# Conditioned residual matrix products over eight batches in seven-product form

A Trainium2 kernel in raw Bass, and a series of changes to it. Each change is traced through the code, then its result is given.

The kernel multiplies eight batches of activations by weights that are built per batch from a shared base and a low-rank conditioned term. Plain batches use direct products, while batches in `FAST` use the seven products of `STEPS`, whose operands t1 to t4 and s1 to s4 are sums and differences of quarters. The scalar engine copies each operand's high part into the rings `xs` and `qs`, the vector engine subtracts it to form the low part, and the tensor engine accumulates three products per pair in PSUM banks. Quarters of x are loaded by the sync queue into six raw buffers that `comes_free` hands from batch to batch, and accumulating DMAs from gpsimd form some of the sums in place. Counting semaphores such as `x_hi`, `x_lo`, `x_stepped`, `tile_done` and `bank_free` order the engines.

## The inputs

The reference program's inputs, by name, type and shape:

~~~text
x: float32 [8, 1024, 512]
cond_1024: float32 [8, 512]
L0_cond_base_layer: float32 [512, 512]
L0_cond_w1: float32 [512, 512]
L0_cond_b1: float32 [512]
L0_cond_w2: float32 [512, 8192]
L0_cond_b2: float32 [8192]
L0_cond_ln_g: float32 [512]
L0_cond_ln_b: float32 [512]
L1_cond_weight: float32 [512, 512]
~~~

## The kernel

This version passes the check below. Parts that the changes do not touch are left out, as marked.

~~~python
from contextlib import ExitStack
import concourse.bass as bass
from concourse import mybir
ALU = mybir.AluOpType
ACT = mybir.ActivationFunctionType
F32 = mybir.dt.float32
F32R = mybir.dt.float32r
P = 128
B = 8
T = 1024
D = 512
RANK = 8
KC = D // P
HALVES = 2
TH = T // HALVES
UNITS = 16
STORED = 5
BANKS = 4
RTMP = 2
LN_EPS = 1e-5
D_EPS = 1e-8
YS_SCALE = float(D) ** -0.5
STREAMS = 7
PAIRS = 4
RAW = 6
X_RING = 4
Q_RING = 8
FAST = (1, 3, 4, 5, 6, 7)
STEPS = (("a11", "b11", 0, True), ("a12", "b21", 2, True), ("s2", "t2", 0, False), ("s3", "t3", 2, True),
         ("s1", "t1", 0, False), ("s4", "b22", 0, False), ("a22", "t4", 2, False))
X_QUARTER = {"b11": (0, 0), "b21": (0, 1), "b12": (1, 0), "b22": (1, 1)}
X_LAST = {(0, 0): "t1", (0, 1): "t4", (1, 0): "t3", (1, 1): "b22", "sum": "t2"}
X_HOME = {"b11": (0, 0), "b21": (0, 1), "b22": (1, 1), "t1": (0, 0), "t3": (1, 0), "t4": (0, 1), "t2": "sum"}
X_LOADS = (((1, 0), (0, 0), (0, 1), (1, 1)), ((0, 0), (0, 1), (1, 0), (1, 1)))
Q_HOME = {"a11": (0, 0), "a12": (0, 1), "a22": (1, 1), "s2": (0, 0), "s3": (1, 0), "s4": (0, 1), "s1": "sum"}
ORDER = (1, 3, 0, 5, 6, 7)
NO = {b: i for i, b in enumerate(ORDER)}
FIRST = 3
PAIR = (2, 4)
PAIR_SLOT = {"b11": 0, "b21": 1, "t2": 2, "t3": 3, "t1": 4, "b22": 0, "t4": 1}
PAIR_T = ("b11", "b21", "t2", "t1", "t3", "b22", "t4")
PAIR_S = ("s1", "s3", "s2", "s4")
LATE_AT = {(3, 4): (5, 0), (3, 5): (5, 1), (3, 6): (5, 2), (4, 0): (5, 3), (4, 4): (6, 0), (4, 5): (6, 1),
           (4, 6): (6, 2), (5, 0): (6, 3), (5, 5): (7, 0), (5, 6): (7, 1), (6, 0): (7, 2), (6, 1): (7, 3)}
W2_AFTER = {(1, 2): 7, ("pair", 1): 5, ("pair", 4): 4}
W2_HOME = (0, 1, 2, 3, 4, 5, 6, 0, 1, 2, 3, 4, 0, 1, 2, 3)
def cond_residual_kernel(nc, xT, condp, w0T, w0n, w1n, wm, w2u, b2q, out):
    ctx = ExitStack()
    with ctx:
        def sb(name, shape, dt=F32):
            return ctx.enter_context(nc.sbuf_tensor(name, shape, dt))
        def sem(name):
            return ctx.enter_context(nc.semaphore(name))
# ... lines 54 to 84 left out
        d_row = nc.dram_tensor("d_row", (P, KC), F32).ap()
# ... lines 86 to 97 left out
        def w0_quarter(i, j):
            return w0raw[:, 2 * j:2 * j + 2, 2 * P * i:2 * P * i + 2 * P]
        s_raw = {"s1": s1_raw, "s3": w0_quarter(1, 0), "s2": w0_quarter(0, 0), "s4": w0_quarter(0, 1)}
        def w1_part(i, j, k):
            return w1s[:, 2 * i + k, 2 * P * j:2 * P * j + 2 * P]
        def pair_block(o, j):
            return base[:, PAIR[0] - 1:PAIR[1]:PAIR[1] - PAIR[0], o, 2 * P * j:2 * P * j + 2 * P]
# ... lines 105 to 108 left out
        tiles = [ctx.enter_context(nc.psum_tensor(f"tile{i}", [P, D], F32)) for i in range(BANKS)]
        acc2 = ctx.enter_context(nc.psum_tensor("acc2", [P, D], F32))
        spare = ctx.enter_context(nc.psum_tensor("spare", [P, D], F32))
        aux = [ctx.enter_context(nc.psum_tensor(f"aux{i}", [P, D], F32)) for i in range(2)]
# ... lines 113 to 175 left out
        p_lo = sem("p_lo")
        x_hi = sem("x_hi")
        x_lo = sem("x_lo")
        x_stepped = sem("x_stepped")
        t3_added = sem("t3_added")
        t1_added = sem("t1_added")
        t4_added = sem("t4_added")
        dts_turned = sem("dts_turned")
        q_stepped = sem("q_stepped")
        block_out = sem("block_out")
        s_stepped = sem("s_stepped")
        s_hi = sem("s_hi")
        s_lo = sem("s_lo")
# ... lines 189 to 196 left out
        EARLY = FIRST * KC
# ... lines 198 to 200 left out
        for b in range(B):
# ... lines 202 to 226 left out
                    q_used.append(n_tile + HALVES * KC)
                n_tile += HALVES * KC
            n_act += HALVES * KC
            if b in FAST:
                b12, b11, b21, t2, b22, left = comes_free
                homes = {(1, 0): b12, (0, 0): b11, (0, 1): b21, "sum": t2, (1, 1): b22}
                comes_free = [left, b12, b11, t2, b22, b21]
            else:
                homes = {(h, cp): comes_free[2 * h + cp] for h in range(HALVES) for cp in range(2)}
                comes_free = comes_free[4:] + comes_free[:4]
            for home, at in homes.items():
                raw_at[b, home], raw_after[b, home] = at, had[at]
                had[at] = x_op[b, ("t4" if home == "sum" else X_LAST[home]) if b in FAST else home] + 1
                if home != "sum":
                    loads[at] += 1
                    raw_loads[b, home] = loads[at]
        def x_raw(b, home):
            return raw[raw_at[b, home]]
        def raw_loaded(engine, b, home):
            engine.wait_ge(x_loaded[raw_at[b, home]], 16 * raw_loads[b, home])
        def x_slot(b, x):
            return xs[:, x_op[b, x] % X_RING]
        def q_slot(b, q):
            return qs[:, q_op[b, q] % Q_RING]
        def q_raw(b, home):
            if home == "sum":
                return q_sum[:]
            i, j = home
            return base[:, (b - 1) % STORED, 2 * j:2 * j + 2, 2 * P * i:2 * P * i + 2 * P]
        def late_fast(b):
            return KC * len([f for f in FAST if STORED <= f <= b])
        def keep(b, cc):
            return (b - 1) * KC + cc + 1
# ... lines 260 to 270 left out
        def _(sp):
            def load_w2(unit):
                at = W2_HOME[unit]
                if at in W2_HOME[:unit]:
                    sp.wait_ge(acc2_steps, max(u for u in range(unit) if W2_HOME[u] == at) + 1)
                elif at == 5:
                    sp.wait_ge(h_turned, 1)
                elif at == 6:
                    sp.wait_ge(h_done, 1)
                sp.dma_start(streams[at], w2u[unit]).then_inc(w2_loaded[at], 16)
            def load_x(b, h, cp):
                at = raw_at[b, (h, cp)]
                if raw_after[b, (h, cp)]:
                    sp.wait_ge(x_lo, raw_after[b, (h, cp)])
                else:
                    sp.wait_ge(acc2_steps, UNITS)
                sp.dma_start(raw[at], xT[b, h, cp]).then_inc(x_loaded[at], 16)
            sp.dma_start(cond_prm[:], condp).then_inc(cond_loaded, 16)
            sp.dma_start(w1s[:, 0], w1n[:, 0]).then_inc(w1_loaded[0], 16)
            sp.dma_start(w1s[:, 1], w1n[:, 1]).then_inc(w1_loaded[1], 16)
            sp.dma_start(w0raw[:, 1], w0T[:, 1]).then_inc(w0_loaded[1], 16)
            for kc in range(2, KC):
                sp.dma_start(w1s[:, kc], w1n[:, kc]).then_inc(w1_loaded[kc], 16)
            for kc in range(2, KC):
                sp.dma_start(w0raw[:, kc], w0T[:, kc]).then_inc(w0_loaded[kc], 16)
            sp.dma_start(wms, wm).then_inc(wm_loaded, 16)
            for unit in range(UNITS):
                load_w2(unit)
            sp.wait_ge(mask_ready, 1)
            sp.dma_start(b2s, b2q).then_inc(b2_loaded, 16)
            sp.wait_ge(t_lo, len(PAIR_T))
            sp.dma_start(w0nat, w0n).then_inc(w0n_loaded, 16)
            def store_block(b, name, slot):
                h, oh = int(name[2]) - 1, int(name[1]) - 1
                sp.wait_ge(block_out, dve_no[b, name, 1])
                sp.dma_start(out[b, h, oh], pairs[:, slot]).then_inc(stored[slot], 16)
            for b in range(B):
                quarters = X_LOADS[b not in FAST]
                if b - 2 in FAST and b - 1 in FAST:
                    store_block(b - 2, "c21", 1)
                load_x(b, *quarters[0])
                load_x(b, *quarters[1])
                if b - 1 in FAST:
                    store_block(b - 1, "c11", 0)
                elif b - 2 in FAST:
                    store_block(b - 2, "c21", 1)
                load_x(b, *quarters[2])
                load_x(b, *quarters[3])
                if b - 1 in FAST:
                    store_block(b - 1, "c22", 2)
            if B - 2 in FAST:
                store_block(B - 2, "c21", 1)
            if B - 1 in FAST:
                store_block(B - 1, "c11", 0)
                store_block(B - 1, "c22", 2)
                for m in range(2):
                    sp.wait_ge(block_out, dve_no[B - 1, "c21", m])
                    sp.dma_start(out[B - 1, 0, 1, :, m:m + 1], pairs[:, 1, m:m + 1]).then_inc(stored[1], 16)
            for i in range(PAIRS):
                sp.wait_ge(stored[i], 16 * (B + (i == (1 if B - 1 in FAST else PAIRS - 1))))
        @block.gpsimd
        def _(pool):
            nc.gpsimd.memset(ones[:], 1.0).then_inc(pool_step, 1)
            nc.gpsimd.memset(base[:, 1, 2, 0:2 * P], 0.0).then_inc(pool_step, 1)
            nc.gpsimd.memset(sel3, 0.0).then_inc(pool_step, 1)
            nc.gpsimd.memset(eye4[:], 0.0).then_inc(pool_step, 1)
            pool.wait_ge(pool_step, 4)
            nc.gpsimd.affine_select(out=ident[:], in_=ones[:], compare_op=ALU.is_equal, fill=0.0, base=0,
                                    pattern=[[-1, P]], channel_multiplier=1).then_inc(consts_ready, 1)
            nc.gpsimd.affine_select(out=sel3, in_=sel3, compare_op=ALU.not_equal, fill=1.0, base=0,
                                    pattern=[[-4, 32], [-1, 4]], channel_multiplier=1).then_inc(consts_ready, 1)
            nc.gpsimd.affine_select(out=eye4[:], in_=eye4[:], compare_op=ALU.not_equal, fill=1.0, base=0,
                                    pattern=[[-1, 4], [1, 4]], channel_multiplier=0).then_inc(consts_ready, 1)
            pool.wait_ge(consts_ready, 3)
            for c in range(2):
                for g in range(2):
                    for q in range(2):
                        src = ident[:, q * 64:(q + 1) * 64].rearrange("p (r b) -> p r b", b=B)[:, :, 4 * g:4 * g + 4]
                        dst = perm[:, 2 * c + g].rearrange("p (u v r b) -> p u v r b", u=2, v=2, b=4)
                        for i in range(2):
                            at = dst[:, q, i] if c else dst[:, i, q]
                            nc.gpsimd.tensor_copy(at, src).then_inc(perm_ready, 1)
            def add_t3(b):
                raw_loaded(pool, b, (1, 0))
                nc.gpsimd.dma_start(x_raw(b, (1, 0)), xT[b, 1, 1], accum_op=ALU.add).then_inc(t3_added, 16)
            def add_t1(b):
                pool.wait_ge(x_lo, x_op[b, "b11"] + 1)
                pool.wait_ge(x_stepped, FAST.index(b) + 1)
                nc.gpsimd.dma_start(x_raw(b, (0, 0)), xT[b, 1, 0], accum_op=ALU.add).then_inc(t1_added, 16)
            def add_t4(b):
                pool.wait_ge(x_lo, x_op[b, "b21"] + 1)
                pool.wait_ge(x_stepped, FAST.index(b) + 1)
                nc.gpsimd.dma_start(x_raw(b, (0, 1)), x_raw(b, "sum"), accum_op=ALU.add).then_inc(t4_added, 16)
            def masked(b):
                if b < 4:
                    pool.wait_ge(squared, 1)
                else:
                    pool.wait_ge(squared, 2)
                if b == 2:
                    pool.wait_ge(tile_done, EARLY)
                elif b > 2:
                    pool.wait_ge(ac_done, keep(b - 2, KC - 1))
                nc.gpsimd.tensor_scalar(amk[:, b % 2], asq[:, b // 4].bitcast(F32), mask[:, 0, b % 4:b % 4 + 1], None,
                                        ALU.mult).then_inc(amk_ready, 1)
            pool.wait_ge(mask_ready, 1)
            masked(0)
            masked(1)
            masked(2)
            add_t3(1)
            masked(3)
            add_t1(1)
            add_t4(1)
            masked(4)
            add_t3(3)
            masked(5)
            add_t1(3)
            add_t4(3)
            masked(6)
            add_t3(4)
            add_t1(4)
            add_t4(4)
            add_t3(5)
            masked(7)
            add_t1(5)
            add_t4(5)
            add_t3(6)
            add_t1(6)
            add_t4(6)
            add_t3(7)
            add_t1(7)
            add_t4(7)
        @block.scalar
        def _(act):
            nc.scalar.dma_start(w0raw[:, 0], w0T[:, 0]).then_inc(w0_loaded[0], 16)
            act.wait_ge(pool_step, 1)
            nc.scalar.activation(lns[:, 15, 0:1], ones[:, 0:1], ACT.Sqrt)
            def w0_high(kc):
                act.wait_ge(w0_eyed, kc + 1)
                nc.scalar.copy(w0s[:, 0, kc], w0raw[:, kc]).then_inc(w0_hi, 1)
            def r_high(b, kc):
                act.wait_ge(r_eyed, b * KC + kc + 1)
                rs_free(act, b, kc)
                nc.scalar.copy(rs[:, kc, 0], rtmp[:, kc % RTMP]).then_inc(r_hi, 1)
# ... lines 414 to 460 left out
            def t_high(x):
                nc.scalar.copy(pair_t(x)[:, 0], pair_raw[x]).then_inc(t_hi, 1)
            def pair_evacuate(name, j, oh, h):
                for m in range(2):
                    act.wait_ge(pair_done, 2 * j + m + 1)
                    nc.scalar.copy(pair_block(2 * oh + m, h),
                                   tiles[m][:].rearrange("p (g n) -> p g n", g=2)).then_inc(pair_copied, 1)
# ... lines 468 to 494 left out
            pair_evacuate("b", 2, 1, 0)
            r_high(2, 2)
            r_high(2, 3)
            pair_evacuate("c", 4, 1, 1)
            def x_high(b, x):
                home = X_HOME[x] if b in FAST else x
                if b in FAST and x == "t2":
                    act.wait_ge(x_stepped, FAST.index(b) + 1)
                elif b in FAST and x[0] == "t":
                    act.wait_ge({"t1": t1_added, "t3": t3_added, "t4": t4_added}[x], 16 * (FAST.index(b) + 1))
                else:
                    raw_loaded(act, b, home)
                if x_op[b, x] >= X_RING:
                    act.wait_ge(tile_done, x_used[x_op[b, x] - X_RING])
                nc.scalar.copy(x_slot(b, x)[:, 0], x_raw(b, home)).then_inc(x_hi, 1)
            def squared_rows(to, g, bank, n):
                act.wait_ge(perm_done, n)
                nc.scalar.copy(to[:, g], bank[:]).then_inc(squared, 1)
            def q_high(b, q):
                if b == 0:
                    act.wait_ge(tile_done, EARLY - KC + q + 1)
                    src = tiles[q][:]
                elif b in FAST:
                    if Q_HOME[q] == "sum" or q[0] == "s":
                        act.wait_ge(q_stepped, 4 * FAST.index(b) + {"s1": 1, "s3": 2, "s2": 3, "s4": 4}[q])
                    elif b < STORED:
                        act.wait_ge(p_summed, keep(b, KC - 1))
                    else:
                        act.wait_ge(late_kept, late_fast(b) - (2 if q == "a11" else 0))
                    src = q_raw(b, Q_HOME[q])
                else:
                    act.wait_ge(p_summed, keep(b, q))
                    src = base[:, b - 1, q, :]
                if q_op[b, q] >= Q_RING:
                    act.wait_ge(tile_done, q_used[q_op[b, q] - Q_RING])
                to = q_slot(b, q)[:, 0]
                if b in FAST:
                    to = to.rearrange("p (k n) -> p k n", k=2)
                nc.scalar.copy(to, src).then_inc(p_hi, 1)
            def r_scaled_ahead(b, kc):
                act.wait_ge(r_lo, NO[b] * KC + kc + 1 - RTMP)
                nc.scalar.activation(rtmp[:, kc % RTMP], w1s[:, kc], ACT.Copy,
                                     scale=ys[:, b, kc:kc + 1]).then_inc(r_scaled, 1)
# ... lines 538 to 555 left out
            for cc in range(KC):
                q_high(0, cc)
            def evacuate_out(b, h, o):
                slot = 2 * h + o // 2
                act.wait_ge(tile_done, tile_no[b, h, o])
# ... lines 561 to 569 left out
            def evacuate_block(b, name, j, slot, oh):
                for m in range(2):
                    act.wait_ge(tile_done, tile_no[b, j, m])
                    if m == 0:
                        act.wait_ge(stored[slot], 16 * b)
                    o = 2 * oh + m
                    by = dts_neg if name in ("c", "c12") else dts
                    nc.scalar.activation(pairs[:, slot, m], tiles[m][:], ACT.Copy,
                                         scale=by[:, b, o:o + 1]).then_inc(bank_free, 1)
            def keep_late(b, j):
                if (b, j) in LATE_AT:
                    n, cc = LATE_AT[b, j]
                    act.wait_ge(ac_done, keep(n, cc))
                    nc.scalar.copy(base[:, (n - 1) % STORED, cc], ranks[cc][:]).then_inc(late_kept, 1)
            def plain_batch(b):
                n = b + 1
                x_high(b, (1, 0))
                if b > 0:
                    r_high(NO[STORED], 0)
                    r_high(NO[STORED], 1)
                evacuate_out(b, 0, 0)
                x_high(b, (1, 1))
                if b > 0:
                    r_scaled_ahead(STORED, 2)
                    r_scaled_ahead(STORED, 3)
                evacuate_out(b, 0, 1)
                if b > 0:
                    r_high(NO[STORED], 2)
                    r_high(NO[STORED], 3)
                evacuate_out(b, 0, 2)
                evacuate_out(b, 0, 3)
                q_high(n, "a11")
                q_high(n, "a12")
                x_high(n, "b11")
                evacuate_out(b, 1, 0)
                x_high(n, "b21")
                evacuate_out(b, 1, 1)
                q_high(n, "s2")
                q_high(n, "s3")
                evacuate_out(b, 1, 2)
                evacuate_out(b, 1, 3)
            def store_last_quarter(b):
                act.wait_ge(bank_free, act_no[b, "c12", 1])
                nc.scalar.dma_start(out[b, 1, 0], pairs[:, 3]).then_inc(stored[3], 16)
            def fast_batch(b):
                n = b + 1
                late = n + 1 if STORED <= n < B - 1 else None
                keep_late(b - 1, 6)
                if b - 1 not in FAST:
                    x_high(b, "t2")
                    q_high(b, "s1")
                evacuate_block(b, "a", 0, 0, 0)
                x_high(b, "t3")
                q_high(b, "s4")
                q_high(b, "a22")
                keep_late(b, 0)
                if late:
                    r_high(NO[late], 0)
                    r_high(NO[late], 1)
                x_high(b, "t1")
                keep_late(b, 1)
                if late:
                    r_scaled_ahead(late, 2)
                    r_scaled_ahead(late, 3)
                if b == B - 2:
                    q_high(n, "a11")
                    q_high(n, "a12")
                x_high(b, "b22")
                evacuate_block(b, "b", 2, 1, 1)
                if late:
                    r_high(NO[late], 2)
                    r_high(NO[late], 3)
                x_high(b, "t4")
                if n not in FAST:
                    if n < B:
                        q_high(n, 0)
                        q_high(n, 1)
                    evacuate_block(b, "c", 4, 2, 1)
                    if n < B:
                        x_high(n, (0, 0))
                        q_high(n, 2)
                        q_high(n, 3)
                        x_high(n, (0, 1))
                    evacuate_block(b, "c12", 5, 3, 0)
                    store_last_quarter(b)
                    return
                if b < B - 2:
                    q_high(n, "a11")
                x_high(n, "b11")
                evacuate_block(b, "c", 4, 2, 1)
                x_high(n, "b21")
                keep_late(b, 4)
                if b < B - 2:
                    q_high(n, "a12")
                evacuate_block(b, "c12", 5, 3, 0)
                store_last_quarter(b)
                x_high(n, "t2")
                q_high(n, "s2")
                q_high(n, "s3")
                q_high(n, "s1")
                keep_late(b, 5)
                if STORED < n + 2 < B:
                    r_scaled_ahead(n + 2, 0)
                    r_scaled_ahead(n + 2, 1)
            for b in range(B):
                if b in FAST:
                    fast_batch(b)
                else:
                    plain_batch(b)
        @block.vector
        def _(dve):
# ... lines 681 to 690 left out
            def row(i, n=KC * B):
                return lns[:, i, 0:n]
            def by_chunk(i):
                return lns[:, i].rearrange("p (k b) -> p k b", k=KC)
            def turned(i):
                return aux[0][:, i * P:(i + 1) * P].rearrange("p (k c) -> p k c", k=KC)[:, :, 0:B]
            def over_chunks(i):
                return lns[:, i, 0:B].rearrange("p (k b) -> p k b", k=1).to_broadcast([P, KC, B])
# ... lines 699 to 715 left out
            nc.vector.tensor_reduce(over_partitions(13), row(5).rearrange("p (k b) -> p b k", k=KC),
                                    mybir.AxisListType.X, ALU.add).then_inc(sum_done, 1)
            def add_two(kc):
                dve.wait_ge(w0_loaded[kc], 16)
                blk = w0raw[:, kc, kc * P:(kc + 1) * P]
                nc.vector.scalar_tensor_tensor(blk, ident[:], 2.0, blk, ALU.mult, ALU.add).then_inc(w0_eyed, 1)
            def w0_low(kc):
                dve.wait_ge(w0_hi, kc + 1)
                nc.vector.tensor_tensor(w0s[:, 1, kc], w0raw[:, kc], w0s[:, 0, kc].bitcast(F32),
                                        ALU.subtract).then_inc(w0_lo, 1)
            def r_scale(b, kc):
# ... lines 727 to 735 left out
                r_eye(b, kc)
            def r_eye(b, kc):
                n = b * KC + kc
                slot = rtmp[:, kc % RTMP]
                dve.wait_ge(r_scaled, n - KC + 1)
                blk = slot[:, kc * P:(kc + 1) * P]
                nc.vector.scalar_tensor_tensor(blk, ident[:], dinv[:, ORDER[b], kc:kc + 1], blk, ALU.mult,
                                               ALU.add).then_inc(r_eyed, 1)
            def r_low(b, kc):
                dve.wait_ge(r_hi, b * KC + kc + 1)
                nc.vector.tensor_tensor(rs[:, kc, 1], rtmp[:, kc % RTMP], rs[:, kc, 0].bitcast(F32),
                                        ALU.subtract).then_inc(r_lo, 1)
# ... lines 748 to 804 left out
            nc.vector.tensor_tensor(by_chunk(11), turned(2), prm[:, 0].to_broadcast([P, KC, B]),
                                    ALU.add).then_inc(z_ready, 1)
            dve.wait_ge(h_ready, 1)
            dve.wait_ge(consts_ready, 3)
# ... lines 809 to 816 left out
            nc.vector.tensor_reduce(mask[:, 0], sel3.rearrange("p q b -> p b q"), mybir.AxisListType.X,
                                    ALU.add).then_inc(mask_ready, 1)
            nc.vector.tensor_scalar(dts_neg[:], dts[:], -1.0, None, ALU.mult).then_inc(dts_turned, 1)
            dve.wait_ge(dts_turned, 1)
            def t_low(x):
                dve.wait_ge(t_hi, PAIR_T.index(x) + 1)
                nc.vector.tensor_tensor(pair_t(x)[:, 1], pair_raw[x], pair_t(x)[:, 0].bitcast(F32),
                                        ALU.subtract).then_inc(t_lo, 1)
            def pair_eyes(x, i):
                for k in range(2):
                    for g, batch in enumerate(PAIR):
                        blk = pair_raw[x][:, k, 2 * P * g + P * k:2 * P * g + P * k + P]
                        nc.vector.scalar_tensor_tensor(blk, ident[:], dinv[:, batch, 2 * i + k:2 * i + k + 1], blk,
                                                       ALU.mult, ALU.add).then_inc(t_eyed, 1)
            def pair_less(x, i, j, what):
                for k in range(2):
# ... lines 833 to 837 left out
            def pair_add(name, j, copied, oh, h):
                for m in range(2):
# ... lines 840 to 842 left out
                    nc.vector.tensor_tensor(to, tiles[2 + m][:].rearrange("p (g n) -> p g n", g=2), to,
                                            ALU.add).then_inc(pair_added, 1)
            nc.vector.tensor_tensor(s1_raw, w0_quarter(1, 0), w0_quarter(1, 1), ALU.add).then_inc(s_stepped, 1)
            nc.vector.tensor_tensor(w0_quarter(1, 0), w0_quarter(1, 0), w0_quarter(0, 0),
                                    ALU.subtract).then_inc(s_stepped, 1)
# ... lines 848 to 877 left out
            t_low("t4")
            dve.wait_ge(t_lo, len(PAIR_T))
            r_build(2)
            pair_add("c22", 3, 4, 1, 1)
            def fix_first(cc):
                dve.wait_ge(w0n_loaded, 16)
                blk = w0nat[:, cc, cc * P:(cc + 1) * P]
                nc.vector.scalar_tensor_tensor(blk, ident[:], 2.0, blk, ALU.mult, ALU.add).then_inc(first_fixed, 1)
                dve.wait_ge(first_fixed, 3 * cc + 1)
                dve.wait_ge(d_spread, 16)
                blk = w0nat[:, cc].rearrange("p (k q) -> p k q", k=KC)
                nc.vector.tensor_tensor(blk, d_rows_all.rearrange("p (q k) -> p k q", k=KC), blk,
                                        ALU.mult).then_inc(first_fixed, 1)
                dve.wait_ge(first_fixed, 3 * cc + 2)
                dve.wait_ge(bank_free, cc + 1)
                nc.vector.tensor_tensor(base[:, 0, cc], base[:, 0, cc], w0nat[:, cc], ALU.add).then_inc(first_fixed, 1)
            def x_low(b, x):
                home = X_HOME[x] if b in FAST else x
                dve.wait_ge(x_hi, x_op[b, x] + 1)
                nc.vector.tensor_tensor(x_slot(b, x)[:, 1], x_raw(b, home), x_slot(b, x)[:, 0].bitcast(F32),
                                        ALU.subtract).then_inc(x_lo, 1)
            def x_sum(b):
                if raw_after[b, "sum"]:
                    dve.wait_ge(x_lo, raw_after[b, "sum"])
                raw_loaded(dve, b, (0, 0))
                dve.wait_ge(t3_added, 16 * (FAST.index(b) + 1))
                nc.vector.tensor_tensor(x_raw(b, "sum"), x_raw(b, (1, 0)), x_raw(b, (0, 0)),
                                        ALU.add).then_inc(x_stepped, 1)
            def q_sums_first(b):
                if b < STORED:
                    dve.wait_ge(p_summed, keep(b, KC - 1))
                a11, a21, a22 = [q_raw(b, k) for k in ((0, 0), (1, 0), (1, 1))]
                nc.vector.tensor_tensor(q_raw(b, "sum"), a22, a21, ALU.subtract).then_inc(q_stepped, 1)
                nc.vector.tensor_tensor(a21, a11, a21, ALU.subtract).then_inc(q_stepped, 1)
            def q_sums_last(b):
                n = 4 * FAST.index(b)
                a11, a12 = q_raw(b, (0, 0)), q_raw(b, (0, 1))
                dve.wait_ge(q_stepped, n + 1)
                nc.vector.scalar_tensor_tensor(a11, q_raw(b, "sum"), -1.0, a11, ALU.mult,
                                               ALU.subtract).then_inc(q_stepped, 1)
                dve.wait_ge(q_stepped, n + 3)
                nc.vector.scalar_tensor_tensor(a12, a12, -1.0, a11, ALU.mult,
                                               ALU.subtract).then_inc(q_stepped, 1)
# ... lines 921 to 926 left out
            dve.wait_ge(acc2_steps, UNITS)
            nc.vector.tensor_tensor(ab, acc2[:], b2s, ALU.add).then_inc(ab_ready, 1)
            dve.wait_ge(a_hi, 2)
            nc.vector.tensor_tensor(asp[64:128, :], ab[64:128, :], asp[64:128, :].bitcast(F32),
# ... lines 931 to 936 left out
            dve.wait_ge(c_halved, 1)
            nc.vector.tensor_tensor(ct, aux[1][0:64, :], c_part, ALU.add).then_inc(c_step, 1)
            dve.wait_ge(c_hi, 1)
            nc.vector.tensor_tensor(csp[64:128, :], ct, csp[0:64, :].bitcast(F32), ALU.subtract).then_inc(c_lo, 1)
            fix_first(1)
            x_low(0, (0, 0))
            x_low(0, (0, 1))
            def p_sum(b, cc):
                if b == ORDER[0]:
                    dve.wait_ge(first_fixed, 3 * cc + 3)
                dve.wait_ge(ac_done, keep(b, cc))
                if b in PAIR:
                    dve.wait_ge(pair_copied, 8)
                    dve.wait_ge(pair_added, 6)
                else:
                    dve.wait_ge(bank_free, NO[b] * KC + cc + 1)
                nc.vector.tensor_tensor(base[:, b - 1, cc, :], ranks[cc][:], base[:, b - 1, cc, :],
                                        ALU.add).then_inc(p_summed, 1)
            def q_low(b, q):
                dve.wait_ge(p_hi, q_op[b, q] + 1)
                to, hi = q_slot(b, q)[:, 1], q_slot(b, q)[:, 0].bitcast(F32)
                if b in FAST:
                    src = q_raw(b, Q_HOME[q])
                    to, hi = [a.rearrange("p (k n) -> p k n", k=2) for a in (to, hi)]
                else:
                    src = tiles[q][:] if b == 0 else base[:, b - 1, q, :]
                nc.vector.tensor_tensor(to, src, hi, ALU.subtract).then_inc(p_lo, 1)
            def finish_block(b, name, j, part, slot, oh):
                for m in range(2):
                    dve.wait_ge(tile_done, tile_no[b, j, m])
                    dve.wait_ge(bank_free, act_no[b, part, m])
                    to = pairs[:, slot, m]
                    o = 2 * oh + m
                    by = dts_neg if name == "c22" else dts
                    nc.vector.scalar_tensor_tensor(to, tiles[2 + m][:], by[:, b, o:o + 1], to, ALU.mult,
                                                   ALU.add).then_inc(block_out, 1)
            for cc in range(KC):
                q_low(0, cc)
            def plain_batch(b):
                n = b + 1
                x_low(b, (1, 0))
                if b > 0:
                    r_eye(NO[STORED], 0)
                    r_eye(NO[STORED], 1)
                    r_low(NO[STORED], 0)
                    r_low(NO[STORED], 1)
                x_low(b, (1, 1))
                if b == 0:
                    fix_first(2)
                    fix_first(3)
                else:
                    r_eye(NO[STORED], 2)
                    r_eye(NO[STORED], 3)
                    r_low(NO[STORED], 2)
                    r_low(NO[STORED], 3)
                for cc in range(KC):
                    p_sum(n, cc)
                q_sums_first(n)
                q_low(n, "a11")
                q_low(n, "a12")
                q_sums_last(n)
                x_low(n, "b11")
                x_low(n, "b21")
                x_sum(n)
                q_low(n, "s2")
                q_low(n, "s3")
                for cc in range(KC):
                    p_sum(n + 1, cc)
            def fast_pair(b):
                n = b + 1
                if b < B - 2:
                    if n >= STORED:
                        dve.wait_ge(late_kept, late_fast(n))
                    q_low(n, "a11")
                x_low(n, "b11")
                x_sum(n)
                if b < B - 2:
                    q_sums_first(n)
                finish_block(b, "c22", 3, "c", 2, 1)
                x_low(n, "b21")
                if b < B - 2:
                    q_low(n, "a12")
                    q_sums_last(n)
                if (b, 5) in LATE_AT:
                    x_low(n, "t2")
                    q_low(n, "s2")
                    q_low(n, "s3")
                    q_low(n, "s1")
                    finish_block(b, "c21", 6, "b", 1, 1)
                else:
                    finish_block(b, "c21", 6, "b", 1, 1)
                    x_low(n, "t2")
                    q_low(n, "s2")
                    q_low(n, "s3")
                    q_low(n, "s1")
            def fast_batch(b):
                n = b + 1
                late = n + 1 if STORED <= n < B - 1 else None
                if b - 1 not in FAST:
                    x_low(b, "t2")
                    q_low(b, "s1")
                if late:
                    r_eye(NO[late], 0)
                    r_eye(NO[late], 1)
                    r_low(NO[late], 0)
                    r_low(NO[late], 1)
                finish_block(b, "c11", 1, "a", 0, 0)
                x_low(b, "t3")
                if late:
                    r_eye(NO[late], 2)
                    r_eye(NO[late], 3)
                x_low(b, "t1")
                if late:
                    r_low(NO[late], 2)
                    r_low(NO[late], 3)
                q_low(b, "s4")
                q_low(b, "a22")
                if b == B - 2:
                    dve.wait_ge(late_kept, late_fast(n))
                    q_sums_first(n)
                    q_low(n, "a11")
                    q_low(n, "a12")
                    q_sums_last(n)
                x_low(b, "b22")
                x_low(b, "t4")
                if n in FAST:
                    fast_pair(b)
                    return
                if n < B:
                    q_low(n, 0)
                    q_low(n, 1)
                finish_block(b, "c22", 3, "c", 2, 1)
                if n < B:
                    x_low(n, (0, 0))
                    q_low(n, 2)
                    q_low(n, 3)
                    x_low(n, (0, 1))
                finish_block(b, "c21", 6, "b", 1, 1)
            for b in range(B):
                if b in FAST:
                    fast_batch(b)
                else:
                    plain_batch(b)
        @block.tensor
        def _(pe):
            pe.wait_ge(pool_step, 1)
            def warm_up(n):
                for _ in range(n):
                    nc.tensor.matmul(tiles[BANKS - 1][:, 0:P], ones[:], ones[:], start=True, stop=True)
            def narrow(at, small, wide, ready=None):
                for kc in range(KC):
                    if ready:
# ... lines 1089 to 1154 left out
            def rank_tile(b, cc, start=True):
                pe.wait_ge(amk_ready, b + 1)
                return nc.tensor.matmul((ranks[cc] if b else tiles[cc])[:], amk[:, b % 2, cc * P:(cc + 1) * P],
                                        csq[:, b // 4], start=start, stop=True)
            def rank(b, cc):
                rank_free(b, cc)
                rank_tile(b, cc).then_inc(ac_done, 1)
            def late_base(b, cc):
                rank_free(b, cc)
                cols = slice(cc * P, (cc + 1) * P)
                for kc in range(KC):
                    if cc == 0:
                        pe.wait_ge(r_lo, NO[b] * KC + kc + 1)
                    for u, v in ((0, 0), (0, 1), (1, 0)):
                        last = nc.tensor.matmul(ranks[cc][:], w0s[:, u, kc, cols], rs[:, kc, v],
                                                start=kc == 0 and (u, v) == (0, 0), stop=False)
                if cc == KC - 1:
                    last.then_inc(r_used, 3)
                rank_tile(b, cc, start=False).then_inc(ac_done, 1)
# ... lines 1174 to 1206 left out
            def pair_product(between):
                copied = {2: 0, 4: 2, 5: 4}
                added = {3: 0, 6: 2}
                for j, (q, x, bank, opens) in enumerate(STEPS):
                    pe.wait_ge(t_lo, PAIR_T.index(x) + 1)
                    if q[0] == "s":
                        pe.wait_ge(s_lo, PAIR_S.index(q) + 1)
                    for m in range(2):
                        if j < 2:
# ... lines 1216 to 1271 left out
            def bank_ready(b, j, m):
                at = j + m
                if b == 0:
                    pe.wait_ge(p_lo, at + 1)
                elif b - 1 in FAST:
                    pe.wait_ge(*((bank_free, act_no[b - 1, "c12", at]) if at < 2
                                 else (block_out, dve_no[b - 1, "c21", at - 2])))
                else:
                    pe.wait_ge(bank_free, act_no[b - 1, 1, at])
            def plain_batch(b):
                n = b + 1
                for h in range(HALVES):
                    for o in range(KC):
                        if h == 0:
                            bank_ready(b, o, 0)
                        else:
                            pe.wait_ge(bank_free, act_no[b, 0, o])
                        cols = slice(o * P, (o + 1) * P)
                        for cc in range(KC):
                            if o == 0:
                                pe.wait_ge(x_lo, x_op[b, (h, cc // 2)] + 1)
                                if h == 0:
                                    pe.wait_ge(p_lo, q_op[b, cc] + 1)
                            for u, v in ((0, 0), (0, 1), (1, 0)):
                                last = nc.tensor.matmul(tiles[o][:], q_slot(b, cc)[:, u, cols],
                                                        x_slot(b, (h, cc // 2))[:, v, cc % 2],
                                                        start=cc == 0 and (u, v) == (0, 0),
                                                        stop=cc == KC - 1 and (u, v) == (1, 0))
                        last.then_inc(tile_done, 1)
                        if h == 0:
                            rank(n, o)
                        elif h == 1:
                            rank(n + 1, o)
            given = {2: "a", 3: "c11", 4: "b", 5: "c", 6: "c22"}
            def fast_batch(b):
                n = b + 1
                for j, (q, x, bank, opens) in enumerate(STEPS):
                    pe.wait_ge(x_lo, x_op[b, x] + 1)
                    pe.wait_ge(p_lo, q_op[b, q] + 1)
                    for m in range(2):
                        if j < 2:
                            bank_ready(b, bank, m)
                        elif bank == 0:
                            pe.wait_ge(bank_free, act_no[b, given[j], m])
                        else:
                            pe.wait_ge(block_out, dve_no[b, given[j], m])
                        for k in range(2):
                            cols = slice(k * 2 * P + m * P, k * 2 * P + (m + 1) * P)
                            for u, v in ((0, 0), (0, 1), (1, 0)):
                                last = nc.tensor.matmul(tiles[bank + m][:], q_slot(b, q)[:, u, cols],
                                                        x_slot(b, x)[:, v, k],
                                                        start=opens and k == 0 and (u, v) == (0, 0),
                                                        stop=k == 1 and (u, v) == (1, 0), skip_group_check=True)
                        last.then_inc(tile_done, 1)
                    if (b, j) in LATE_AT:
                        late_base(*LATE_AT[b, j])
            for b in range(B):
                if b in FAST:
                    fast_batch(b)
                else:
                    plain_batch(b)
def kernel(**inputs):
# ... lines 1334 to 1336 left out
    def chunked(a):
        return np.ascontiguousarray(a.reshape(KC, P, -1).transpose(1, 0, 2))
    def columns(a):
        return np.ascontiguousarray(a.reshape(KC, P).T)
# ... lines 1341 to 1359 left out
    aps = {k: nc.dram_tensor(f"in_{k}", v.shape, F32, kind="ExternalInput").ap() for k, v in arrays.items()}
    out = nc.dram_tensor("out", (B, HALVES, 2, P, 2, TH), F32, kind="ExternalOutput").ap()
# ... lines 1362 to 1365 left out
~~~

## The check

Each version is built for the chip and then run in the instruction-level simulator with its race detector on. The run must end, and the outputs must be finite and agree with the reference within bounds. A version can fail by a data race (a PSUM bank conflict among them), a semaphore race, a deadlock, NaN or inf, wrong values, a read of memory that it has not written, or a refusal by the build. The simulator fills memory that was never written with NaN and refuses most reads of bytes that still belong to an earlier tile.

## Change 1, to the kernel above

~~~diff
--- before.py
+++ after.py
@@ -179,7 +179,6 @@
         x_stepped = sem("x_stepped")
         t3_added = sem("t3_added")
         t1_added = sem("t1_added")
-        t4_added = sem("t4_added")
         dts_turned = sem("dts_turned")
         q_stepped = sem("q_stepped")
         block_out = sem("block_out")
@@ -355,12 +354,8 @@
                 nc.gpsimd.dma_start(x_raw(b, (1, 0)), xT[b, 1, 1], accum_op=ALU.add).then_inc(t3_added, 16)
             def add_t1(b):
                 pool.wait_ge(x_lo, x_op[b, "b11"] + 1)
-                pool.wait_ge(x_stepped, FAST.index(b) + 1)
+                pool.wait_ge(x_stepped, 2 * FAST.index(b) + 1)
                 nc.gpsimd.dma_start(x_raw(b, (0, 0)), xT[b, 1, 0], accum_op=ALU.add).then_inc(t1_added, 16)
-            def add_t4(b):
-                pool.wait_ge(x_lo, x_op[b, "b21"] + 1)
-                pool.wait_ge(x_stepped, FAST.index(b) + 1)
-                nc.gpsimd.dma_start(x_raw(b, (0, 1)), x_raw(b, "sum"), accum_op=ALU.add).then_inc(t4_added, 16)
             def masked(b):
                 if b < 4:
                     pool.wait_ge(squared, 1)
@@ -379,26 +374,20 @@
             add_t3(1)
             masked(3)
             add_t1(1)
-            add_t4(1)
             masked(4)
             add_t3(3)
             masked(5)
             add_t1(3)
-            add_t4(3)
             masked(6)
             add_t3(4)
             add_t1(4)
-            add_t4(4)
             add_t3(5)
             masked(7)
             add_t1(5)
-            add_t4(5)
             add_t3(6)
             add_t1(6)
-            add_t4(6)
             add_t3(7)
             add_t1(7)
-            add_t4(7)
         @block.scalar
         def _(act):
             nc.scalar.dma_start(w0raw[:, 0], w0T[:, 0]).then_inc(w0_loaded[0], 16)
@@ -498,10 +487,10 @@
             pair_evacuate("c", 4, 1, 1)
             def x_high(b, x):
                 home = X_HOME[x] if b in FAST else x
-                if b in FAST and x == "t2":
-                    act.wait_ge(x_stepped, FAST.index(b) + 1)
+                if b in FAST and x in ("t2", "t4"):
+                    act.wait_ge(x_stepped, 2 * FAST.index(b) + (1 if x == "t2" else 2))
                 elif b in FAST and x[0] == "t":
-                    act.wait_ge({"t1": t1_added, "t3": t3_added, "t4": t4_added}[x], 16 * (FAST.index(b) + 1))
+                    act.wait_ge(t3_added if x == "t3" else t1_added, 16 * (FAST.index(b) + 1))
                 else:
                     raw_loaded(act, b, home)
                 if x_op[b, x] >= X_RING:
@@ -896,12 +885,20 @@
                 dve.wait_ge(x_hi, x_op[b, x] + 1)
                 nc.vector.tensor_tensor(x_slot(b, x)[:, 1], x_raw(b, home), x_slot(b, x)[:, 0].bitcast(F32),
                                         ALU.subtract).then_inc(x_lo, 1)
-            def x_sum(b):
+            def x_sums(b):
+                x_sums_first(b)
+                x_sums_last(b)
+            def x_sums_first(b):
                 if raw_after[b, "sum"]:
                     dve.wait_ge(x_lo, raw_after[b, "sum"])
                 raw_loaded(dve, b, (0, 0))
                 dve.wait_ge(t3_added, 16 * (FAST.index(b) + 1))
                 nc.vector.tensor_tensor(x_raw(b, "sum"), x_raw(b, (1, 0)), x_raw(b, (0, 0)),
+                                        ALU.add).then_inc(x_stepped, 1)
+            def x_sums_last(b):
+                dve.wait_ge(x_stepped, 2 * FAST.index(b) + 1)
+                dve.wait_ge(x_lo, x_op[b, "b21"] + 1)
+                nc.vector.tensor_tensor(x_raw(b, (0, 1)), x_raw(b, (0, 1)), x_raw(b, "sum"),
                                         ALU.add).then_inc(x_stepped, 1)
             def q_sums_first(b):
                 if b < STORED:
@@ -997,7 +994,7 @@
                 q_sums_last(n)
                 x_low(n, "b11")
                 x_low(n, "b21")
-                x_sum(n)
+                x_sums(n)
                 q_low(n, "s2")
                 q_low(n, "s3")
                 for cc in range(KC):
@@ -1009,11 +1006,12 @@
                         dve.wait_ge(late_kept, late_fast(n))
                     q_low(n, "a11")
                 x_low(n, "b11")
-                x_sum(n)
+                x_sums_first(n)
                 if b < B - 2:
                     q_sums_first(n)
                 finish_block(b, "c22", 3, "c", 2, 1)
                 x_low(n, "b21")
+                x_sums_last(n)
                 if b < B - 2:
                     q_low(n, "a12")
                     q_sums_last(n)
~~~

The change drops the accumulating DMA `add_t4` and forms t4 with a vector add in `x_sums_last`, so that `x_stepped` takes two increments per fast batch. Two things are to be checked: whether every wait on `x_stepped` names the count its own step reaches, and whether the in-place add into `x_raw(b, (0, 1))` runs only after b21's readers finish and before t4 is copied.

`x_stepped` is incremented by `x_sums_first` and `x_sums_last`, each run once per fast batch. `x_sums_last` waits for `2 * FAST.index(b) + 1`, so the first step gives the odd count and the last the even one: 5 and 6 for batch 4. The vector engine reaches batch 5's `x_sums_first` only behind `x_low(4, "t4")`, which waits on `x_hi` from the copy that waited for 6. Hence 5, named by `add_t1(4)` and t2, and 6, named by t4, mean batch 4's own steps.

b21 is read from `x_raw(b, (0, 1))` by the scalar copy and by `x_low`, and `x_low` waits on `x_hi` for that copy. `x_sums_last` waits for `x_lo` at `x_op[b, "b21"] + 1`, so both reads are over before it writes, and its `x_stepped` wait completes "sum". `x_high` copies t4 only at the even count. In `plain_batch` and in `fast_pair`, `x_low(n, "b21")` and `x_sums_first` precede the add, so `x_sums_last` waits only on the vector engine's own earlier instructions and no circle forms.

Verdict: it passes the check.

Result: the version passed the check.

## Change 2, on top of change 1

~~~diff
--- before.py
+++ after.py
@@ -229,13 +229,13 @@
             if b in FAST:
                 b12, b11, b21, t2, b22, left = comes_free
                 homes = {(1, 0): b12, (0, 0): b11, (0, 1): b21, "sum": t2, (1, 1): b22}
-                comes_free = [left, b12, b11, t2, b22, b21]
+                comes_free = [left, t2, b12, b11, b22, b21]
             else:
                 homes = {(h, cp): comes_free[2 * h + cp] for h in range(HALVES) for cp in range(2)}
                 comes_free = comes_free[4:] + comes_free[:4]
             for home, at in homes.items():
                 raw_at[b, home], raw_after[b, home] = at, had[at]
-                had[at] = x_op[b, ("t4" if home == "sum" else X_LAST[home]) if b in FAST else home] + 1
+                had[at] = x_op[b, X_LAST[home] if b in FAST else home] + 1
                 if home != "sum":
                     loads[at] += 1
                     raw_loads[b, home] = loads[at]
~~~

The change reorders the raw buffers in `comes_free` and records t2, not t4, as the last use of the "sum" buffer. Two things are to be checked: whether every read of `x_raw(b, "sum")`, the one in `x_sums_last` included, is over once `x_lo` passes t2's count, and whether the waits of `load_x` and `x_sums_first` under the new order can all be met.

"sum" is read by the scalar copy of t2, by `x_low(b, "t2")` and by `x_sums_last`. `x_low` waits on `x_hi`, so the copy is over. `x_sums_last(n)` stands ahead of `x_low(n, "t2")` in the vector program, both in `fast_pair` and after `plain_batch`. The Trainium skill's page "PSUM — Partial Sum Buffer" calls the vector queue strict FIFO, so the add has taken its inputs before t2's subtraction finishes. At t2's count every read is over.

Between fast batches the new list hands on b12 from `left`, b11 from "sum", b21 from b12, "sum" from b11, and b22 from b22. For batch 5, `load_x` therefore waits in turn for batch 3's t4 and batch 4's t2, t3 and b22, and `x_sums_first(5)` for batch 4's t1. All these `x_low` calls precede `fast_pair(4)`. `store_block(4, "c11", 0)`, between the loads, needs `finish_block` ahead of `x_low(4, "t3")`. Batch 2 waits for batch 0's (1, 1) and batch 1's t2, t3 and t1; `x_sums_first(3)` for batch 2's (0, 1). Each precedes its waiter's consumer.

Verdict: it passes the check.

Result: the version passed the check.

## Change 3, to the kernel above

~~~diff
--- before.py
+++ after.py
@@ -25,7 +25,7 @@
 RAW = 6
 X_RING = 4
 Q_RING = 8
-FAST = (1, 3, 4, 5, 6, 7)
+FAST = (1, 2, 3, 4, 5, 6, 7)
 STEPS = (("a11", "b11", 0, True), ("a12", "b21", 2, True), ("s2", "t2", 0, False), ("s3", "t3", 2, True),
          ("s1", "t1", 0, False), ("s4", "b22", 0, False), ("a22", "t4", 2, False))
 X_QUARTER = {"b11": (0, 0), "b21": (0, 1), "b12": (1, 0), "b22": (1, 1)}
@@ -40,8 +40,9 @@
 PAIR_SLOT = {"b11": 0, "b21": 1, "t2": 2, "t3": 3, "t1": 4, "b22": 0, "t4": 1}
 PAIR_T = ("b11", "b21", "t2", "t1", "t3", "b22", "t4")
 PAIR_S = ("s1", "s3", "s2", "s4")
-LATE_AT = {(3, 4): (5, 0), (3, 5): (5, 1), (3, 6): (5, 2), (4, 0): (5, 3), (4, 4): (6, 0), (4, 5): (6, 1),
-           (4, 6): (6, 2), (5, 0): (6, 3), (5, 5): (7, 0), (5, 6): (7, 1), (6, 0): (7, 2), (6, 1): (7, 3)}
+LATE_AT = {(2, 5): (5, 0), (2, 6): (5, 1), (3, 0): (5, 2), (3, 1): (5, 3), (3, 5): (6, 0), (3, 6): (6, 1),
+           (4, 5): (6, 2), (4, 6): (6, 3), (5, 5): (7, 0), (5, 6): (7, 1), (6, 0): (7, 2), (6, 1): (7, 3)}
+RIGHT_IN = {2: 5, 3: 6, 5: 7}
 W2_AFTER = {(1, 2): 7, ("pair", 1): 5, ("pair", 4): 4}
 W2_HOME = (0, 1, 2, 3, 4, 5, 6, 0, 1, 2, 3, 4, 0, 1, 2, 3)
 def cond_residual_kernel(nc, xT, condp, w0T, w0n, w1n, wm, w2u, b2q, out):
@@ -380,13 +381,17 @@
             masked(3)
             add_t1(1)
             add_t4(1)
+            add_t3(2)
             masked(4)
+            add_t1(2)
+            add_t4(2)
             add_t3(3)
             masked(5)
+            masked(6)
             add_t1(3)
             add_t4(3)
-            masked(6)
             add_t3(4)
+            masked(7)
             add_t1(4)
             add_t4(4)
             add_t3(5)
@@ -613,7 +618,7 @@
                 nc.scalar.dma_start(out[b, 1, 0], pairs[:, 3]).then_inc(stored[3], 16)
             def fast_batch(b):
                 n = b + 1
-                late = n + 1 if STORED <= n < B - 1 else None
+                late = RIGHT_IN.get(b)
                 keep_late(b - 1, 6)
                 if b - 1 not in FAST:
                     x_high(b, "t2")
@@ -640,16 +645,8 @@
                     r_high(NO[late], 2)
                     r_high(NO[late], 3)
                 x_high(b, "t4")
-                if n not in FAST:
-                    if n < B:
-                        q_high(n, 0)
-                        q_high(n, 1)
+                if n == B:
                     evacuate_block(b, "c", 4, 2, 1)
-                    if n < B:
-                        x_high(n, (0, 0))
-                        q_high(n, 2)
-                        q_high(n, 3)
-                        x_high(n, (0, 1))
                     evacuate_block(b, "c12", 5, 3, 0)
                     store_last_quarter(b)
                     return
@@ -668,9 +665,9 @@
                 q_high(n, "s3")
                 q_high(n, "s1")
                 keep_late(b, 5)
-                if STORED < n + 2 < B:
-                    r_scaled_ahead(n + 2, 0)
-                    r_scaled_ahead(n + 2, 1)
+                if n in RIGHT_IN and b > 1:
+                    r_scaled_ahead(RIGHT_IN[n], 0)
+                    r_scaled_ahead(RIGHT_IN[n], 1)
             for b in range(B):
                 if b in FAST:
                     fast_batch(b)
@@ -975,20 +972,9 @@
             def plain_batch(b):
                 n = b + 1
                 x_low(b, (1, 0))
-                if b > 0:
-                    r_eye(NO[STORED], 0)
-                    r_eye(NO[STORED], 1)
-                    r_low(NO[STORED], 0)
-                    r_low(NO[STORED], 1)
                 x_low(b, (1, 1))
-                if b == 0:
-                    fix_first(2)
-                    fix_first(3)
-                else:
-                    r_eye(NO[STORED], 2)
-                    r_eye(NO[STORED], 3)
-                    r_low(NO[STORED], 2)
-                    r_low(NO[STORED], 3)
+                fix_first(2)
+                fix_first(3)
                 for cc in range(KC):
                     p_sum(n, cc)
                 q_sums_first(n)
@@ -1031,10 +1017,13 @@
                     q_low(n, "s1")
             def fast_batch(b):
                 n = b + 1
-                late = n + 1 if STORED <= n < B - 1 else None
+                late = RIGHT_IN.get(b)
                 if b - 1 not in FAST:
                     x_low(b, "t2")
                     q_low(b, "s1")
+                if b == 2:
+                    for cc in range(KC):
+                        p_sum(3, cc)
                 if late:
                     r_eye(NO[late], 0)
                     r_eye(NO[late], 1)
@@ -1051,6 +1040,9 @@
                     r_low(NO[late], 3)
                 q_low(b, "s4")
                 q_low(b, "a22")
+                if b == 2:
+                    for cc in range(KC):
+                        p_sum(4, cc)
                 if b == B - 2:
                     dve.wait_ge(late_kept, late_fast(n))
                     q_sums_first(n)
@@ -1059,18 +1051,10 @@
                     q_sums_last(n)
                 x_low(b, "b22")
                 x_low(b, "t4")
-                if n in FAST:
+                if n < B:
                     fast_pair(b)
                     return
-                if n < B:
-                    q_low(n, 0)
-                    q_low(n, 1)
                 finish_block(b, "c22", 3, "c", 2, 1)
-                if n < B:
-                    x_low(n, (0, 0))
-                    q_low(n, 2)
-                    q_low(n, 3)
-                    x_low(n, (0, 1))
                 finish_block(b, "c21", 6, "b", 1, 1)
             for b in range(B):
                 if b in FAST:
@@ -1298,10 +1282,7 @@
                                                         start=cc == 0 and (u, v) == (0, 0),
                                                         stop=cc == KC - 1 and (u, v) == (1, 0))
                         last.then_inc(tile_done, 1)
-                        if h == 0:
-                            rank(n, o)
-                        elif h == 1:
-                            rank(n + 1, o)
+                        rank(h + 1, o)
             given = {2: "a", 3: "c11", 4: "b", 5: "c", 6: "c22"}
             def fast_batch(b):
                 n = b + 1
@@ -1323,6 +1304,10 @@
                                                         start=opens and k == 0 and (u, v) == (0, 0),
                                                         stop=k == 1 and (u, v) == (1, 0), skip_group_check=True)
                         last.then_inc(tile_done, 1)
+                    if b == 1 and j >= len(STEPS) - KC:
+                        rank(3, j - len(STEPS) + KC)
+                    elif b == 2 and j < KC:
+                        rank(4, j)
                     if (b, j) in LATE_AT:
                         late_base(*LATE_AT[b, j])
             for b in range(B):
~~~

The change makes batch 2 fast, moves the `rank`, `masked`, `p_sum` and `LATE_AT` steps, and has both scalar and vector engines choose late batches from `RIGHT_IN`. Two things are to be checked: whether the new places of `rank`, `p_sum` and `masked` leave no circular wait through `ac_done`, and whether each late batch's `rs` is filled before `late_base` reads it and kept until `r_used`.

`ac_done` stands at 8 after `plain_batch(0)`, 12 after batch 1, 16 after batch 2's step 3, and 20 after `late_base` at (3, 1). `masked(6)` waits for 16 ahead of `add_t1(3)` and the new `masked(7)` for 20 ahead of `add_t1(4)`. Both counts come before the steps that use those t1, so no circle starts there. For `rs`, `late_base` waits for `r_lo` per kc at cc 0 and raises `r_used` on the last product over `rs` at cc 3.

The third place is `masked(7)` itself. It now follows `add_t3(4)`, and the older call still follows `add_t3(5)`. Both write `amk[:, 1]` and wait for `ac_done` at 20, which covers `masked(5)`. The first call reports through `amk_ready` at 8, awaited by `rank_tile(7, ...)` from (5, 5). Batch 5 gets there only past its t1, from `add_t1(5)`, behind the second call. No wait orders the two writes: a data race.

By the Trainium skill's "GPSIMD Engine Reference", each core serves its own 16 partitions in turn, and the values are equal, so a chip would not be harmed.

Verdict: it fails with a data race.

Result: the version failed with a data race.

~~~text
RaceCondition: Single-core race (core 0)
WRITE(amk) without proper synchronization with prior op WRITE(amk) which is Pool instruction #46, but this WRITE is only synchronized with Pool instructions through #42.
Prior Instruction I-283 :  PL TensorScalarPtr wait:S[ac_done]>=20 out=[dt.float32r@amk_set+512:[[1024, 128], [1, 512]]] in=[dt.float32@asq_set+512:[[1024, 128], [1, 512]], dt.float32@mask_set+3:[[8, 128], [1, 1]]] op0=AluOpType.mult reverse0=False op1=AluOpType.bypass reverse1=False apply_transpose=False is_tensor_scalar_addr=False is_scalar_tensor_tensor=False is_tensor_tensor_scan=False negate_second_output=False  update:S[amk_ready]++1
[cut]
~~~
